# A change to a kernel

A Trainium2 kernel in raw Bass. Each change is traced through the code before it is run; then its result is given, and at the end why.

## The inputs

From the reference program:

~~~python
kernel_name = 'mk_prb_d1_jaxref_r8_66ae17'
_drawn_inputs = setup_inputs
def setup_inputs(seed: int=0):
    np.random.seed(seed)
    _w = jnp.asarray
    def _L0_attn_setup():
        import jax, jax.numpy as jnp
        import numpy as np
        HIDDEN = 256
        HEADS = 16
        HEAD_DIM = HIDDEN // HEADS
        NEG = -10000000000.0
        key = jax.random.key(seed)
        k1, k2, k3 = jax.random.split(key, 3)
        x = jax.random.normal(k1, (2, 256, HIDDEN), dtype=jnp.float32)
        w_qkv = jax.random.normal(k2, (HIDDEN, 3 * HIDDEN), dtype=jnp.float32) / np.sqrt(HIDDEN)
        w_out = jax.random.normal(k3, (HIDDEN, HIDDEN), dtype=jnp.float32) / np.sqrt(HIDDEN)
        return {'x': x, 'w_qkv': w_qkv, 'w_out': w_out}
    _L0_attn_in = _L0_attn_setup()
    def _L0_ffn_setup():
        import jax, jax.numpy as jnp
        import numpy as np
        BF16 = jnp.bfloat16
        E4M3 = jnp.float8_e4m3fn
        FEATURES = 256
        HIDDEN = 1024
        B, S = (4, 256)
        def _qdot(x, w, out_dtype=BF16):
            return jnp.dot(x.astype(E4M3), w.astype(E4M3), preferred_element_type=out_dtype)
        key = jax.random.key(seed)
        k1, k2, k3 = jax.random.split(key, 3)
        x = jax.random.normal(k1, (B, S, FEATURES), dtype=BF16)
        w_gating = jax.random.normal(k2, (2, FEATURES, HIDDEN), dtype=jnp.float32) / np.sqrt(FEATURES)
        w_linear = jax.random.normal(k3, (HIDDEN, FEATURES), dtype=jnp.float32) / np.sqrt(HIDDEN)
        return {'x': x, 'w_gating': w_gating, 'w_linear': w_linear}
    _L0_ffn_in = _L0_ffn_setup()
    _d = {'L0_attn_x': _L0_attn_in['x'], 'L0_attn_w_qkv': _L0_attn_in['w_qkv'], 'L0_attn_w_out': _L0_attn_in['w_out'], 'L0_ffn_w_gating': _L0_ffn_in['w_gating'], 'L0_ffn_w_linear': _L0_ffn_in['w_linear']}
    _x0 = _d['L0_attn_x']
    _d['L0_attn_x'] = jax.random.normal(jax.random.fold_in(jax.random.key(seed), 1), (16, 256, 256), dtype=_x0.dtype)
    del _x0
    return _d
def setup_inputs(seed=0):
    import zlib
    import numpy as np
    out = dict(_drawn_inputs(seed))
    spreads = {}
    factors = {}
    for name, (base, spread) in spreads.items():
        noise = np.random.default_rng([zlib.crc32(name.encode()), seed]).standard_normal(out[name].shape)
        drawn = base * np.exp(spread * noise) if base else spread * noise
        out[name] = jnp.asarray(drawn.astype(out[name].dtype))
    for name, factor in factors.items():
        out[name] = (out[name] * factor).astype(out[name].dtype)
    return out
~~~

## The kernel

This version passes the check below. Parts that the changes do not touch are left out, as marked.

~~~python
from contextlib import ExitStack
import concourse.bass as bass
from concourse import mybir
F32 = mybir.dt.float32
F32R = mybir.dt.float32r
BF16 = mybir.dt.bfloat16
FP8 = mybir.dt.float8e4
ALU = mybir.AluOpType
ACT = mybir.ActivationFunctionType
AXIS_X = mybir.AxisListType.X
P = 128
EPS = 1e-5
MASKED = -1e30
def attention_ffn(nc, x, w_qkv, w_out, w_gating, w_linear, out):
    B, S, D = x.shape
    H = 16
    DH = D // H
    HID = w_linear.shape[0]
    KD = D // P
    TILES = B * S // P
    CT = 4
    C = CT * P
    CHUNKS = TILES // CT
    J = HID // P
    QT = S // P
    HG = 4
    PAIRS = H // 2
    UNITS = 6
    NB = 4
    ROW = P // 2 - 1
    WARM_UP = 30
    Q_SCALE = DH ** -0.5
    QLO, QHI, KHI, KLO = range(4)
    x_tiles = x.rearrange("b (t p) d -> p (b t) d", p=P)
    out_tiles = out.rearrange("b (t p) d -> b p t d", p=P)
    xt_store = nc.dram_tensor("xt_store", (B, P, 2 * KD, S), F32, kind="Internal").ap()
    ctx = ExitStack()
    with ctx:
        def sb(name, shape, dt):
            return ctx.enter_context(nc.sbuf_tensor(name, shape, dt))
        def sem(name):
            return ctx.enter_context(nc.semaphore(name))
        xres = sb("xres", [P, TILES, D], F32)
# ... lines 44 to 48 left out
        wq_part = sb("wq_part", [P, 2, KD, 4 * D], F32R)
# ... lines 50 to 53 left out
        def xt_home(c):
            return stack[NB - 1][:, 0:PAIRS // 2, :, :].rearrange("p (a k h) z s -> p a k (h z s)", a=2, k=KD) if c == 1 else xt_part
# ... lines 56 to 66 left out
        ident = sb("ident", [P, P], F32)
# ... lines 68 to 70 left out
        xs = [sb(f"xs{i}", [P, 2, KD, S], F32R) for i in range(2)]
        qk_part = sb("qk_part", [P, 2, 4, S], F32R)
        v_aug = [sb(f"v_aug{i}", [P, QT, H, 2 * DH], F32) for i in range(3)]
        row_max = sb("row_max", [P, 2, QT, H], F32)
        neg_max = [sb(f"neg_max{i}", [PAIRS, S], F32R) for i in range(2)]
        qk_raw = w_raw[:, 1, :].rearrange("p (g a s) -> p g a s", g=2, a=2)
# ... lines 77 to 80 left out
        ot_part = xt_part[:, :, :, 0:S]
        ps = ctx.enter_context(nc.psum_tensor("ps", [P, 8, 512], F32))
        max_ps, exp_ps, pv_ps, misc = ps[:, 0:3, :], ps[:, 3:5, :], ps[:, 5, :], ps[:, 6:8, :]
        gate_ps, up_ps = [max_ps[:, 0, :], max_ps[:, 1, :]], [max_ps[:, 2, :], pv_ps]
        down_ps = [exp_ps[:, 0, :], exp_ps[:, 1, :]]
        def xt_ps(c, k):
            return exp_ps[:, k, :] if c == 0 else misc[:, k, :]
# ... lines 88 to 98 left out
        xs_in = [sem(f"xs_in{i}") for i in range(2)]
        qk_ready = [sem(f"qk_ready{i}") for i in range(2)]
# ... lines 101 to 103 left out
        v_ready, v_done = sem("v_ready"), sem("v_done")
        stacked = [sem(f"stacked{i}") for i in range(2)]
        max_ready, max_done = sem("max_ready"), sem("max_done")
        qk_copied = [sem(f"qk_copied{i}") for i in range(2)]
        maxt_ready = [sem(f"maxt_ready{i}") for i in range(2)]
        neg_done = [sem(f"neg_done{i}") for i in range(2)]
# ... lines 110 to 113 left out
        den_done, o_norm_done = sem("den_done"), sem("o_norm_done")
        ot_ready, ot_hi, ot_lo, ot_used = sem("ot_ready"), sem("ot_hi"), sem("ot_lo"), sem("ot_used")
        y_done = sem("y_done")
        y_stored = [sem(f"y_stored{i}") for i in range(2)]
        ot_lo_last, out_ready, y_last = sem("ot_lo_last"), sem("out_ready"), sem("y_last")
        def exp_banks(b, n):
            return max_ps[:, 0:2, :] if b == B - 1 and n in (2, 4) else exp_ps
        def pv_bank(b, c):
            return max_ps[:, 2, :] if b == B - 1 and c == 0 else pv_ps
        def maxt_bank(b, c):
            return misc[:, 1, :] if b == B - 1 else misc[:, 1 - c, :]
        def y_bank(b, t):
            return exp_ps[:, t, 0:D] if b == B - 1 else misc[:, 0, t * D:(t + 1) * D]
        block = ctx.enter_context(nc.Block())
        def at(c, n):
            return isinstance(c, int) and c == n
        def by_head(w, which):
            return w.rearrange("p (g j u d) -> p g u d j", g=2, u=2, d=DH) if which < 2 else w
        def by_row(w, which):
            return w.rearrange("p (g u d j) -> p g u d j", g=2, u=2, d=DH) if which < 2 else w
        def settled(eng):
            eng.nop(nofuse=True)
        def has(b):
            return 0 <= b < B
        @block.sync
        def _(sp):
            def load_x(c, n, done):
                sp.dma_start(xres[:, c * CT:(c + n) * CT, :], x_tiles[:, c * CT:(c + n) * CT, :]).then_inc(done, 16)
# ... lines 142 to 144 left out
            def load_wg(i):
                half = slice(i * HID // 2, (i + 1) * HID // 2)
                sp.dma_start(wg_raw[:, :, :, half].rearrange("p g k n -> p (g k) n"),
                             w_gating.rearrange("g (k p) n -> p (g k) n", p=P)[:, :, half]).then_inc(wg_in[i], 16)
# ... lines 149 to 154 left out
            def store_xt(c):
                sp.wait_ge(xt_lo, KD * (c + 1))
                for i in range(C // S):
                    sp.dma_start(xt_store[bass.ds(c * (C // S) + i, 1)].rearrange("b p k s -> (b p) k s"),
                                 xt_home(c)[:, :, :, i * S:(i + 1) * S].rearrange("p a k s -> p (a k) s").bitcast(F32)
                                 ).then_inc(xt_stored, 16)
# ... lines 161 to 179 left out
            def load_xs(b):
                if b >= 2:
                    sp.wait_ge(v_ready, b - 1)
                if b == 2:
                    sp.wait_ge(xt_stored, 16 * B)
                sp.dma_start(xs[b % 2][:, :, :, :].rearrange("p a k s -> p (a k) s").bitcast(F32),
                             xt_store[b]).then_inc(xs_in[b % 2], 16)
            def fill_stack(b, g):
                sp.wait_ge(qk_lo[g], b + 1)
                if b >= NB:
                    sp.wait_ge(exp_ready, UNITS * (b - NB) + 3 * (g + 1))
                half = slice(4 * g, 4 * g + 4)
                for slot, parts in enumerate((slice(QHI, KLO), slice(QHI, KLO + 1, 2), slice(QLO, KLO, 2))):
                    sp.dma_start(stack[b % NB][slot:P:4, half, :, :].bitcast(F32),
                                 qk_part[:, g, parts, :].bitcast(F32)).then_inc(stacked[g], 16)
            def place_max(b, c):
                sp.wait_ge(neg_done[c], b + 1)
                sp.dma_start(stack[b % NB][ROW:P:64, 4 * c:4 * c + 4, 0, :].bitcast(F32),
                             neg_max[c][:, :].bitcast(F32)).then_inc(neg_in[c], 16)
            def store_y(b):
                if b == B - 1:
                    for t in range(QT):
                        sp.wait_ge(y_last, t + 1)
                        sp.dma_start(out_tiles[b][:, t, :], y[b % 2][:, t, :]).then_inc(y_stored[b % 2], 16)
                else:
                    sp.wait_ge(y_done, b + 1)
                    sp.dma_start(out_tiles[b], y[b % 2][:, :, :]).then_inc(y_stored[b % 2], 16)
# ... lines 207 to 217 left out
            for s in range(B + 5):
# ... lines 219 to 223 left out
                    fill_stack(s + 1, 0)
                if s == 0:
                    place_max(0, 0)
                if has(s + 3):
                    load_xs(s + 3)
                if has(s - 4):
                    store_y(s - 4)
                if s >= 1 and has(s):
                    place_max(s, 0)
            for i in range(2):
                sp.wait_ge(y_stored[i], 16 * (B // 2 + i * (QT - 1)))
        @block.gpsimd
        def _(pool):
            chain = [0]
            def link(ins):
                chain[0] += 1
                ins.then_inc(const_step, 1)
                pool.wait_ge(const_step, chain[0])
# ... lines 242 to 248 left out
            def find_rstd(c):
                pool.wait_ge(stats_done, c + 1)
                settled(pool)
                nc.gpsimd.tensor_scalar(var_eps[:], mean_var[:, :, 1], EPS, None, ALU.add).then_inc(eps_added, 1)
                pool.wait_ge(eps_added, c + 1)
                nc.gpsimd.tensor_tensor(rstd[:], var_eps[:], minus_half[:], ALU.pow).then_inc(rstd_done, 1)
# ... lines 255 to 258 left out
            def add_ffn(c, i):
                pool.wait_ge(ffn_done, 2 * c + i + 1)
                t = c * CT + 2 * i
                nc.gpsimd.tensor_tensor(xres[:, t:t + 2, :], xres[:, t:t + 2, :], ffn[:, i], ALU.add).then_inc(residual_done, 1)
            def split_qk(b, g):
                pool.wait_ge(qk_hi[g], b + 1)
                nc.gpsimd.tensor_tensor(qk_part[:, g, QLO:KLO + 1:3, :], qk_raw[:, g, :, :], qk_part[:, g, QHI:KLO, :].bitcast(F32),
                                        ALU.subtract).then_inc(qk_lo[g], 1)
# ... lines 267 to 285 left out
            add_ffn(CHUNKS - 1, 1)
            def mask(b, n):
                pool.wait_ge(exp_done, UNITS * b + n + 1)
                width = P if n % 3 == 0 else 2 * P
                diag = arena[:, n, :, :].rearrange("p e (h q) -> p (e h) q", q=width)[:, :, 0:P]
                nc.gpsimd.affine_select(diag, diag, pattern=[[0, 1024 // width], [1, P]], compare_op=ALU.is_ge, fill=0.0,
                                        base=0, channel_multiplier=-1).then_inc(p_masked[n // 3], 1)
            def split_ot(b, c):
                pool.wait_ge(ot_hi, 2 * b + c + 1)
                nc.gpsimd.tensor_tensor(ot_part[:, 1, c, :], ot_raw[:, c, :], ot_part[:, 0, c, :].bitcast(F32),
                                        ALU.subtract).then_inc(ot_lo, 1)
            for s in range(B):
                if has(s - 2):
                    mask(s - 2, 5)
                if has(s - 3):
                    split_ot(s - 3, 1)
                if s >= 1 and has(s + 1):
                    split_qk(s + 1, 0)
                if has(s - 1):
                    mask(s - 1, 1)
                    mask(s - 1, 2)
                if s >= 1 and has(s + 1):
                    split_qk(s + 1, 1)
                if has(s - 1):
                    mask(s - 1, 3)
                    mask(s - 1, 4)
                if has(s - 2):
                    split_ot(s - 2, 0)
                if s < B - 1:
                    mask(s, 0)
            mask(B - 2, 5)
            split_ot(B - 3, 1)
            for n in range(3):
                mask(B - 1, n)
            split_ot(B - 2, 0)
# ... lines 321 to 325 left out
        def _(dve):
            def tile(c, i):
                return xres[:, bass.ds(c * CT + i, 1), :].rearrange("p a d -> p (a d)")
            def find_stats(c, i):
                if at(c, 0) and i % 2 == 0:
                    dve.wait_ge(x0_in[i // 2], 16)
                elif i == 0:
                    dve.wait_ge(x_in[c - 1], 16)
                ins = nc.vector.bn_stats(stats[:, i, :], tile(c, i))
                if i == CT - 1:
                    ins.then_inc(stats_step, 1)
            def aggregate(c):
                dve.wait_ge(stats_step, c + 1)
                settled(dve)
                for i in range(CT):
                    last = nc.vector.bn_aggr(mean_var[:, i, :], stats[:, i, :])
                last.then_inc(stats_done, 1)
# ... lines 343 to 351 left out
            def split_xt(c, k):
                dve.wait_ge(xt_hi, KD * c + k + 1)
                nc.vector.tensor_tensor(xt_home(c)[:, 1, k, :], xt_ps(c, k), xt_home(c)[:, 0, k, :].bitcast(F32),
                                        ALU.subtract).then_inc(xt_lo, 1)
# ... lines 356 to 368 left out
            def split_wq(i, k):
                cols = slice(i * D, (i + 1) * D)
                dve.wait_ge(wq_hi_done, KD * i + k + 1)
                nc.vector.tensor_tensor(by_row(wq_part[:, 1, k, cols], i), by_head(w_raw[:, k, cols], i),
                                        by_row(wq_part[:, 0, k, cols].bitcast(F32), i), ALU.subtract).then_inc(wq_split, 1)
            def activate(c, j):
                dve.wait_ge(gelu_done, J * c + j + 1)
                dve.wait_ge(up_ready, J * c + j + 1)
                if c >= 2 and j == 0:
                    dve.wait_ge(down_ready, 2 * (c - 1))
                nc.vector.tensor_tensor(act8[c % 2][:, j, :], up_ps[j % 2], gate[:, j % 2, :], ALU.mult, saturate=False).then_inc(act_done, 1)
# ... lines 380 to 428 left out
            def find_max(b, n):
                dve.wait_ge(max_ready, UNITS * b + n + 1)
                if n == 0 and b >= 2:
                    dve.wait_ge(maxt_ready[1], b - 1)
                heads, qt = (4, 0) if n % 3 == 0 else (2, 1)
                width = 512 // heads
                j0 = n // 3 * 4 + (n % 3 - 1) * 2 if qt else n // 3 * 4
                for u in range(2):
                    place = (2 * (UNITS * b + n) + u) % 3
                    for i in range(heads):
                        col = PAIRS * (n // 3) + 4 * u + j0 % 4 + i
                        last = nc.vector.tensor_tensor_reduce(
                            masked[:, place, i * width:(i + 1) * width], max_ps[:, place, i * width:(i + 1) * width],
                            causal[:, 1 - qt:2, :].rearrange("p a k -> p (a k)"), 1.0, -3e38,
                            ALU.add, ALU.max, row_max[:, b % 2, qt, col:col + 1])
                    last.then_inc(max_done, 1)
            def o_to_rows(b, c):
                dve.wait_ge(pv_ready, 2 * b + c + 1)
                nc.vector.transpose(pv_bank(b, c), pv_bank(b, c)).then_inc(o_by_q_done, 1)
            def normalize_o(b, c):
                done = 2 * b + c + 1
                o = pv_bank(b, c).rearrange("p (k e) -> p k e", e=2 * DH)
                dve.wait_ge(o_by_q_done, done)
                nc.vector.reciprocal(r_den[:, :], o[:, :, DH]).then_inc(den_done, 1)
                dve.wait_ge(den_done, done)
                nc.vector.tensor_tensor(o_norm[:, :].rearrange("p (k u d) -> p u k d", u=2, d=DH),
                                        o.rearrange("p (u k) e -> p u k e", u=2)[:, :, :, 0:DH],
                                        r_den[:, :].rearrange("p (u k) -> p u k", u=2).unsqueeze(3).broadcast_to([P, 2, S // 32, DH]),
                                        ALU.mult).then_inc(o_norm_done, 1)
                dve.wait_ge(o_norm_done, done)
                if b >= 1:
                    dve.wait_ge(ot_lo, done - 2)
                nc.vector.transpose(ot_raw[:, c, :], o_norm[:, :]).then_inc(ot_ready, 1)
            def add_x(b):
                dve.wait_ge(ot_used, 2 * b + 2)
                if b >= 2:
                    dve.wait_ge(y_stored[b % 2], 16 * (b // 2))
                nc.vector.tensor_tensor(y[b % 2][:, :, :], misc[:, 0, :].rearrange("p (t d) -> p t d", t=QT),
                                        xres[:, b * QT:(b + 1) * QT, :], ALU.add).then_inc(y_done, 1)
            for s in range(B):
                if has(s - 1):
                    find_max(s - 1, 5)
                if has(s - 2):
                    o_to_rows(s - 2, 0)
                if has(s):
                    find_max(s, 0)
                    find_max(s, 1)
                if has(s - 2):
                    normalize_o(s - 2, 0)
                if has(s):
                    find_max(s, 2)
                if has(s - 2):
                    o_to_rows(s - 2, 1)
                if has(s):
                    find_max(s, 3)
                    find_max(s, 4)
                if has(s - 2):
                    normalize_o(s - 2, 1)
                if has(s - 3):
                    add_x(s - 3)
            find_max(B - 1, 5)
            o_to_rows(B - 2, 0)
            normalize_o(B - 2, 0)
            add_x(B - 3)
# ... lines 493 to 498 left out
            dve.wait_ge(ot_hi, 2 * B)
            nc.vector.tensor_tensor(ot_part[:, 1, 1, :], ot_raw[:, 1, :], ot_part[:, 0, 1, :].bitcast(F32), ALU.subtract).then_inc(ot_lo_last, 1)
            dve.wait_ge(y_stored[1], 16 * (B // 2 - 1))
            for t in range(QT):
                dve.wait_ge(out_ready, t + 1)
                nc.vector.tensor_tensor(y[1][:, t, :], y_bank(B - 1, t), xres[:, (B - 1) * QT + t, :], ALU.add).then_inc(y_last, 1)
        @block.scalar
        def _(act):
            def cast_xt(c, k):
                act.wait_ge(xt_ready, KD * c + k + 1)
                nc.scalar.copy(x8[c % 2][:, k, :], xt_ps(c, k), saturate=False).then_inc(x8_done, 1)
            def round_xt(c, k):
                if c >= 2 and k == 0:
                    act.wait_ge(xt_stored, 16 * (C // S) * c)
                nc.scalar.copy(xt_home(c)[:, 0, k, :], xt_ps(c, k)).then_inc(xt_hi, 1)
            def gelu(c, j):
                act.wait_ge(gate_ready, J * c + j + 1)
                if c >= 1 or j >= 2:
                    act.wait_ge(act_done, J * c + j - 1)
                nc.scalar.activation(gate[:, j % 2, :], gate_ps[j % 2], ACT.Gelu_apprx_tanh).then_inc(gelu_done, 1)
            def copy_ffn(c, i):
                act.wait_ge(down_ready, 2 * c + i + 1)
                if c >= 1:
                    act.wait_ge(residual_done, 2 * c + i - 1)
                nc.scalar.copy(ffn[:, i], down_ps[i].rearrange("p (t d) -> p t d", t=2)).then_inc(ffn_done, 1)
            def round_wq(i, k):
                if i == k == 0:
                    act.wait_ge(wq_scaled, 1)
                cols = slice(i * D, (i + 1) * D)
                nc.scalar.copy(by_row(wq_part[:, 0, k, cols], i), by_head(w_raw[:, k, cols], i)).then_inc(wq_hi_done, 1)
            def copy_qk(b, g):
                act.wait_ge(qk_ready[g], b + 1)
                if b >= 1:
                    act.wait_ge(qk_lo[g], b)
                nc.scalar.copy(qk_raw[:, g, :, :], misc[:, 1, :].rearrange("p (a s) -> p a s", a=2)).then_inc(qk_copied[g], 1)
            def round_qk(b, g):
                act.wait_ge(qk_copied[g], b + 1)
                if b >= 1:
                    act.wait_ge(stacked[g], 48 * b)
                nc.scalar.copy(qk_part[:, g, QHI:KLO, :], qk_raw[:, g, :, :]).then_inc(qk_hi[g], 1)
            def evacuate_v(b):
                act.wait_ge(v_ready, b + 1)
                if b < 3:
                    act.wait_ge(v_ones, 3)
                else:
                    act.wait_ge(pv_ready, 2 * (b - 2))
                nc.scalar.copy(v_aug[b % 3][:, :, :, 0:DH], misc[:, 0, :].rearrange("p (t h d) -> p t h d", t=QT, h=H)).then_inc(v_done, 1)
            def negate_max(b, c):
                act.wait_ge(maxt_ready[c], b + 1)
                if b >= 1:
                    act.wait_ge(neg_in[c], 16 * b)
                nc.scalar.mul(neg_max[c][:, :], maxt_bank(b, c)[0:PAIRS, 0:S], -1.0).then_inc(neg_done[c], 1)
            def exponent(b, n):
                act.wait_ge(exp_ready, UNITS * b + n + 1)
                if b >= 1 and n % 3 == 0:
                    act.wait_ge(pv_ready, 2 * (b - 1) + n // 3 + 1)
                nc.scalar.activation(arena[:, n, :, :], exp_banks(b, n), ACT.Exp).then_inc(exp_done, 1)
            def round_ot(b, c):
                act.wait_ge(ot_ready, 2 * b + c + 1)
                if b == 0:
                    act.wait_ge(xt_stored, 16 * B)
                else:
                    act.wait_ge(ot_used, 2 * b + c - 1)
                nc.scalar.copy(ot_part[:, 0, c, :], ot_raw[:, c, :]).then_inc(ot_hi, 1)
# ... lines 563 to 624 left out
            exponent(1, 0)
            round_qk(3, 0)
            for s in range(2, B):
                if has(s - 1):
                    negate_max(s - 1, 1)
                    exponent(s - 1, 1)
                if has(s - 3):
                    round_ot(s - 3, 1)
                if has(s + 1):
                    copy_qk(s + 1, 1)
                if has(s - 1):
                    exponent(s - 1, 2)
                if has(s + 1):
                    evacuate_v(s + 1)
                if has(s - 1):
                    exponent(s - 1, 3)
                if has(s):
                    negate_max(s, 0)
                if has(s - 2):
                    round_ot(s - 2, 0)
                if has(s - 1):
                    exponent(s - 1, 4)
                if has(s + 1):
                    round_qk(s + 1, 1)
                if has(s - 1):
                    exponent(s - 1, 5)
                if has(s + 2):
                    copy_qk(s + 2, 0)
                if s < B - 1:
# ... lines 654 to 668 left out
        def _(pe):
            def transpose_x(c, k):
                if k == 0:
                    pe.wait_ge(xn_done, c + 1)
                if c >= 2:
                    pe.wait_ge(xt_lo, KD * (c - 1) + k + 1)
                for i in range(CT):
                    last = nc.tensor.transpose(xt_ps(c, k)[:, i * P:(i + 1) * P], xn[:, i, k * P:(k + 1) * P], ident[:])
                last.then_inc(xt_ready, 1)
            def keep_warm(n, bank):
                for i in range(n):
                    nc.tensor.transpose(bank[:, 0:P], ident[:], ident[:])
# ... lines 681 to 714 left out
            TERMS = [(a, z, kt) for a, z in ((0, 0), (0, 1), (1, 0)) for kt in range(KD)]
            def project_qk(b, u):
                if u == 0:
                    pe.wait_ge(xs_in[b % 2], 16 * (b // 2 + 1))
                for s in range(2):
                    col = s * D + u * P
                    for i, (a, z, kt) in enumerate(TERMS):
                        last = nc.tensor.matmul(misc[:, 1, s * S:(s + 1) * S], wq_part[:, a, kt, col:col + P],
                                                xs[b % 2][:, z, kt, :], start=(i == 0), stop=(i == len(TERMS) - 1))
                last.then_inc(qk_ready[u], 1)
            def project_v(b):
                for t in range(QT):
                    for i, (a, z, kt) in enumerate(TERMS):
                        last = nc.tensor.matmul(misc[:, 0, t * D:(t + 1) * D], xs[b % 2][:, z, kt, t * P:(t + 1) * P],
                                                wq_part[:, a, kt, 2 * D:3 * D], start=(i == 0), stop=(i == len(TERMS) - 1))
                last.then_inc(v_ready, 1)
# ... lines 731 to 736 left out
            for c in range(CHUNKS):
                for j in range(J):
# ... lines 739 to 748 left out
                    if c == CHUNKS - 1:
# ... lines 750 to 755 left out
                        if j == 2:
                            pe.wait_ge(qk_copied[0], 1)
                            project_qk(0, 1)
                        if j == 3:
                            pe.wait_ge(qk_copied[1], 1)
                            project_qk(1, 0)
                        if j == 5:
                            pe.wait_ge(qk_copied[0], 2)
                            project_qk(1, 1)
            def max_scores(b, n):
                unit = UNITS * b + n
                st = stack[b % NB]
                if n % 3 == 0:
                    pe.wait_ge(stacked[n // 3], 48 * (b + 1))
                if 2 * unit - 1 >= 1:
                    pe.wait_ge(max_done, 2 * unit - 1)
                heads, qt = (4, 0) if n % 3 == 0 else (2, 1)
                width = 512 // heads
                j0 = n // 3 * 4 + (n % 3 - 1) * 2 if qt else n // 3 * 4
                for i in range(heads):
                    for u in range(2):
                        rows = slice(64 * u, 64 * u + ROW)
                        last = nc.tensor.matmul(max_ps[:, (2 * unit + u) % 3, i * width:(i + 1) * width],
                                                st[rows, j0 + i, 0, qt * P:(qt + 1) * P], st[rows, j0 + i, 1, 0:width],
                                                start=True, stop=True)
                last.then_inc(max_ready, 1)
            def exp_scores(b, n):
                unit = UNITS * b + n
                st = stack[b % NB]
                if n % 3 == 0:
                    pe.wait_ge(neg_in[n // 3], 16 * (b + 1))
                if unit == 0:
                    pe.wait_ge(ffn_done, 2 * CHUNKS)
                if b == B - 1 and n in (2, 4):
                    pe.wait_ge(max_done, 2 * UNITS * B)
                    if n == 4:
                        pe.wait_ge(exp_done, unit - 1)
                elif b == B - 1 and n in (3, 5):
                    pe.wait_ge(exp_done, unit - 1)
                elif unit >= 1:
                    pe.wait_ge(exp_done, unit)
                heads, kt = (4, 1) if n % 3 == 0 else (2, 0)
                width = 512 // heads
                j0 = n // 3 * 4 if kt else n // 3 * 4 + (n % 3 - 1) * 2
                for i in range(heads):
                    for u in range(2):
                        rows = slice(64 * u, 64 * u + ROW + 1)
                        last = nc.tensor.matmul(exp_banks(b, n)[:, u, i * width:(i + 1) * width],
                                                st[rows, j0 + i, 1, kt * P:(kt + 1) * P], st[rows, j0 + i, 0, kt * P:S],
                                                start=True, stop=True)
                last.then_inc(exp_ready, 1)
            def times_v(b, c):
                va = v_aug[b % 3]
                pe.wait_ge(p_masked[c], 3 * (b + 1))
                if c == 0:
                    pe.wait_ge(v_done, b + 1)
                if b == B - 1:
                    pe.wait_ge(*((max_done, 2 * UNITS * B) if c == 0 else (o_norm_done, 2 * b)))
                elif 2 * b + c >= 1:
                    pe.wait_ge(o_norm_done, 2 * b + c)
                for u in range(2):
                    for kt in range(QT):
                        for i in range(HG):
                            if kt == 0:
                                cols = arena[:, 3 * c + 1 + i // 2, u, i % 2 * S:(i % 2 + 1) * S]
                            else:
                                cols = arena[:, 3 * c, u, i * P:(i + 1) * P]
                            last = nc.tensor.matmul(pv_bank(b, c)[32 * i:32 * i + 32, u * S + kt * P:(u + 1) * S],
                                                    va[:, kt, 2 * (HG * c + i) + u, :], cols,
                                                    start=(kt == 0), stop=(kt == QT - 1), tile_position=(0, 32 * i),
                                                    skip_group_check=True)
                last.then_inc(pv_ready, 1)
            def transpose_max(b, c):
                pe.wait_ge(max_done, 2 * UNITS * b + UNITS * (c + 1))
                for t in range(QT):
                    last = nc.tensor.transpose(maxt_bank(b, c)[0:PAIRS, t * P:(t + 1) * P],
                                               row_max[:, b % 2, t, PAIRS * c:PAIRS * (c + 1)], ident[:])
                last.then_inc(maxt_ready[c], 1)
            def project_out(b, c):
                if 2 * b + c < 2 * B - 1:
                    pe.wait_ge(ot_lo, 2 * b + c + 1)
                else:
                    pe.wait_ge(ot_lo_last, 1)
                for t in range(QT):
                    first = c == 0 and (t == 0 or b == B - 1)
                    for i, (a, z) in enumerate(((0, 0), (0, 1), (1, 0))):
                        last = nc.tensor.matmul(y_bank(b, t), ot_part[:, z, c, t * P:(t + 1) * P],
                                                wq_part[:, a, c, 3 * D:4 * D], start=(first and i == 0), stop=(c == 1 and i == 2),
                                                skip_group_check=True)
                    if b == B - 1 and c == 1:
                        last.then_inc(out_ready, 1)
                if not (b == B - 1 and c == 1):
                    last.then_inc(ot_used, 1)
            pe.wait_ge(gelu_done, J * CHUNKS)
            for n in range(4):
                max_scores(0, n)
                down(CHUNKS - 1, 2 * n)
                down(CHUNKS - 1, 2 * n + 1)
            pe.wait_ge(qk_copied[1], 2)
            transpose_max(0, 0)
            max_scores(0, 4)
            pe.wait_ge(v_done, 1)
            project_v(1)
            max_scores(0, 5)
# ... lines 860 to 874 left out
            exp_scores(0, 3)
            pe.wait_ge(qk_copied[1], 3)
            transpose_max(1, 0)
            max_scores(1, 4)
            exp_scores(0, 4)
            pe.wait_ge(neg_done[0], 2)
            project_qk(3, 0)
            max_scores(1, 5)
            exp_scores(0, 5)
            times_v(0, 0)
            for s in range(2, B):
                if has(s - 1):
                    exp_scores(s - 1, 0)
                if has(s):
                    max_scores(s, 0)
                if has(s - 1):
                    pe.wait_ge(*((y_done, s - 3) if s >= 4 else (v_done, s + 1)))
                    transpose_max(s - 1, 1)
                if has(s + 1):
                    pe.wait_ge(qk_copied[0], s + 2)
                    project_qk(s + 1, 1)
                if has(s):
                    max_scores(s, 1)
                if has(s - 1):
                    exp_scores(s - 1, 1)
                if has(s + 1):
                    pe.wait_ge(neg_done[1], s)
                    project_v(s + 1)
                if has(s - 1):
                    exp_scores(s - 1, 2)
                if has(s):
                    max_scores(s, 2)
                if has(s - 2):
                    times_v(s - 2, 1)
                if has(s - 1):
                    exp_scores(s - 1, 3)
                if has(s):
                    max_scores(s, 3)
                    pe.wait_ge(qk_copied[1], min(s + 2, B))
                    transpose_max(s, 0)
                if has(s - 3):
                    pe.wait_ge(*((v_done, s + 2) if has(s + 1) else (neg_done[1], s) if has(s - 1) else (y_done, s - 3)))
                    project_out(s - 3, 0)
                if has(s - 1):
                    exp_scores(s - 1, 4)
                if has(s):
                    max_scores(s, 4)
                if has(s - 3):
                    project_out(s - 3, 1)
                if has(s + 2):
                    pe.wait_ge(neg_done[0], s + 1)
                    project_qk(s + 2, 0)
                if has(s - 1):
                    exp_scores(s - 1, 5)
                if has(s):
                    max_scores(s, 5)
                if has(s - 1):
                    times_v(s - 1, 0)
            exp_scores(B - 1, 0)
            pe.wait_ge(y_done, B - 3)
            project_out(B - 3, 0)
            pe.wait_ge(neg_done[0], B)
            transpose_max(B - 1, 1)
            project_out(B - 3, 1)
            exp_scores(B - 1, 1)
# ... lines 940 to 943 left out
            times_v(B - 1, 0)
            pe.wait_ge(y_done, B - 2)
            project_out(B - 2, 0)
            keep_warm(4, misc[:, 1, :])
# ... lines 948 to 953 left out
_INS = ["L0_attn_x", "L0_attn_w_qkv", "L0_attn_w_out", "L0_ffn_w_gating", "L0_ffn_w_linear"]
_OUTS = [((16, 256, 256), "float32")]
def kernel(**inputs):
# ... lines 957 to 962 left out
    for name in _INS:
        a = _np.ascontiguousarray(inputs[name])
        arrays[f"in_{name}_dram"] = a
        args.append(nc.dram_tensor(f"in_{name}_dram", a.shape, _mybir.dt.from_np(a.dtype), kind="ExternalInput").ap())
    for i, (shape, dtype) in enumerate(_OUTS):
        dt = _mybir.dt.from_np(_np.dtype(dtype))
        args.append(nc.dram_tensor(f"out_{i}_dram", shape, dt, kind="ExternalOutput").ap())
# ... lines 970 to 974 left out
~~~

## The check

Each version is built for the chip and then run in the instruction-level simulator with its race detector on. The run must end, and the outputs must be finite and agree with the reference within bounds. A version can fail by a data race, a semaphore race, a deadlock, NaN or inf, wrong values, a read of memory that it has not written, or a refusal by the build. The simulator fills memory that was never written with NaN and refuses most reads of bytes that still belong to an earlier tile.

## Change 1, to the kernel above

~~~diff
--- before.py
+++ after.py
@@ -114,16 +114,47 @@
         den_done, o_norm_done = sem("den_done"), sem("o_norm_done")
         ot_ready, ot_hi, ot_lo, ot_used = sem("ot_ready"), sem("ot_hi"), sem("ot_lo"), sem("ot_used")
         y_done = sem("y_done")
+        qk_half = [sem(f"qk_half{i}") for i in range(2)]
+        maxt_half = [sem(f"maxt_half{i}") for i in range(2)]
+        v_half, out_half = sem("v_half"), sem("out_half")
         y_stored = [sem(f"y_stored{i}") for i in range(2)]
         ot_lo_last, out_ready, y_last = sem("ot_lo_last"), sem("out_ready"), sem("y_last")
         def exp_banks(b, n):
             return max_ps[:, 0:2, :] if b == B - 1 and n in (2, 4) else exp_ps
         def pv_bank(b, c):
             return max_ps[:, 2, :] if b == B - 1 and c == 0 else pv_ps
+        def by_halves(b, c):
+            return b >= 2 and (b, c) != (B - 1, 1) or (b, c) == (1, 1)
+        turns = [("max", b, n, u) for b in range(2) for n in range(UNITS) for u in range(2)]
+        for b in range(2, B):
+            for n in range(UNITS):
+                turns += [("max", b, n, 0), ("max", b, n, 1)]
+                if n == 1:
+                    turns.append(("turned", b - 1, 1, 0))
+                if n == 3:
+                    turns.append(("turned", b, 0, 0))
+        turn = {k: i for i, k in enumerate(turns)}
+        def max_bank(b, n, u):
+            return turn["max", b, n, u] % 3
         def maxt_bank(b, c):
+            if by_halves(b, c):
+                return max_ps[:, turn["turned", b, c, 0] % 3, :]
             return misc[:, 1, :] if b == B - 1 else misc[:, 1 - c, :]
-        def y_bank(b, t):
-            return exp_ps[:, t, 0:D] if b == B - 1 else misc[:, 0, t * D:(t + 1) * D]
+        def wait_for_turn(eng, key):
+            if turn[key] >= 3:
+                kind, b, n, u = turns[turn[key] - 3]
+                if kind == "max":
+                    eng.wait_ge(max_done, 2 * (UNITS * b + n) + u + 1)
+                else:
+                    eng.wait_ge(neg_done[n], b + 1)
+        def qk_bank(b, g):
+            return misc[:, :, 0:S] if b > 3 or (b, g) == (3, 1) else misc[:, 1, :].rearrange("p (a s) -> p a s", a=2)
+        def v_bank(b):
+            return misc[:, :, 0:D] if b >= 3 else misc[:, 0, :].rearrange("p (t d) -> p t d", t=QT)
+        def y_banks(b):
+            if b == B - 1:
+                return exp_ps[:, :, 0:D]
+            return misc[:, :, 0:D] if b < B - 3 else misc[:, 0, :].rearrange("p (t d) -> p t d", t=QT)
         block = ctx.enter_context(nc.Block())
         def at(c, n):
             return isinstance(c, int) and c == n
@@ -224,12 +255,12 @@
                     fill_stack(s + 1, 0)
                 if s == 0:
                     place_max(0, 0)
-                if has(s + 3):
-                    load_xs(s + 3)
                 if has(s - 4):
                     store_y(s - 4)
                 if s >= 1 and has(s):
                     place_max(s, 0)
+                if has(s + 3):
+                    load_xs(s + 3)
             for i in range(2):
                 sp.wait_ge(y_stored[i], 16 * (B // 2 + i * (QT - 1)))
         @block.gpsimd
@@ -294,27 +325,18 @@
                 pool.wait_ge(ot_hi, 2 * b + c + 1)
                 nc.gpsimd.tensor_tensor(ot_part[:, 1, c, :], ot_raw[:, c, :], ot_part[:, 0, c, :].bitcast(F32),
                                         ALU.subtract).then_inc(ot_lo, 1)
-            for s in range(B):
-                if has(s - 2):
-                    mask(s - 2, 5)
-                if has(s - 3):
-                    split_ot(s - 3, 1)
-                if s >= 1 and has(s + 1):
+            for s in range(1, B):
+                if has(s + 1):
                     split_qk(s + 1, 0)
-                if has(s - 1):
-                    mask(s - 1, 1)
-                    mask(s - 1, 2)
-                if s >= 1 and has(s + 1):
-                    split_qk(s + 1, 1)
-                if has(s - 1):
-                    mask(s - 1, 3)
-                    mask(s - 1, 4)
+                for n in range(5):
+                    mask(s - 1, n)
                 if has(s - 2):
                     split_ot(s - 2, 0)
-                if s < B - 1:
-                    mask(s, 0)
-            mask(B - 2, 5)
-            split_ot(B - 3, 1)
+                mask(s - 1, 5)
+                if has(s + 1):
+                    split_qk(s + 1, 1)
+                if has(s - 2):
+                    split_ot(s - 2, 1)
             for n in range(3):
                 mask(B - 1, n)
             split_ot(B - 2, 0)
@@ -434,7 +456,7 @@
                 width = 512 // heads
                 j0 = n // 3 * 4 + (n % 3 - 1) * 2 if qt else n // 3 * 4
                 for u in range(2):
-                    place = (2 * (UNITS * b + n) + u) % 3
+                    place = max_bank(b, n, u)
                     for i in range(heads):
                         col = PAIRS * (n // 3) + 4 * u + j0 % 4 + i
                         last = nc.vector.tensor_tensor_reduce(
@@ -463,29 +485,26 @@
                 dve.wait_ge(ot_used, 2 * b + 2)
                 if b >= 2:
                     dve.wait_ge(y_stored[b % 2], 16 * (b // 2))
-                nc.vector.tensor_tensor(y[b % 2][:, :, :], misc[:, 0, :].rearrange("p (t d) -> p t d", t=QT),
+                nc.vector.tensor_tensor(y[b % 2][:, :, :], y_banks(b),
                                         xres[:, b * QT:(b + 1) * QT, :], ALU.add).then_inc(y_done, 1)
             for s in range(B):
+                if has(s - 2):
+                    o_to_rows(s - 2, 0)
                 if has(s - 1):
                     find_max(s - 1, 5)
-                if has(s - 2):
-                    o_to_rows(s - 2, 0)
-                if has(s):
-                    find_max(s, 0)
-                    find_max(s, 1)
+                find_max(s, 0)
                 if has(s - 2):
                     normalize_o(s - 2, 0)
-                if has(s):
-                    find_max(s, 2)
+                find_max(s, 1)
                 if has(s - 2):
                     o_to_rows(s - 2, 1)
-                if has(s):
-                    find_max(s, 3)
-                    find_max(s, 4)
+                find_max(s, 2)
+                find_max(s, 3)
                 if has(s - 2):
                     normalize_o(s - 2, 1)
                 if has(s - 3):
                     add_x(s - 3)
+                find_max(s, 4)
             find_max(B - 1, 5)
             o_to_rows(B - 2, 0)
             normalize_o(B - 2, 0)
@@ -501,7 +520,7 @@
             dve.wait_ge(y_stored[1], 16 * (B // 2 - 1))
             for t in range(QT):
                 dve.wait_ge(out_ready, t + 1)
-                nc.vector.tensor_tensor(y[1][:, t, :], y_bank(B - 1, t), xres[:, (B - 1) * QT + t, :], ALU.add).then_inc(y_last, 1)
+                nc.vector.tensor_tensor(y[1][:, t, :], y_banks(B - 1)[:, t, :], xres[:, (B - 1) * QT + t, :], ALU.add).then_inc(y_last, 1)
         @block.scalar
         def _(act):
             def cast_xt(c, k):
@@ -530,7 +549,7 @@
                 act.wait_ge(qk_ready[g], b + 1)
                 if b >= 1:
                     act.wait_ge(qk_lo[g], b)
-                nc.scalar.copy(qk_raw[:, g, :, :], misc[:, 1, :].rearrange("p (a s) -> p a s", a=2)).then_inc(qk_copied[g], 1)
+                nc.scalar.copy(qk_raw[:, g, :, :], qk_bank(b, g)).then_inc(qk_copied[g], 1)
             def round_qk(b, g):
                 act.wait_ge(qk_copied[g], b + 1)
                 if b >= 1:
@@ -542,7 +561,7 @@
                     act.wait_ge(v_ones, 3)
                 else:
                     act.wait_ge(pv_ready, 2 * (b - 2))
-                nc.scalar.copy(v_aug[b % 3][:, :, :, 0:DH], misc[:, 0, :].rearrange("p (t h d) -> p t h d", t=QT, h=H)).then_inc(v_done, 1)
+                nc.scalar.copy(v_aug[b % 3][:, :, :, 0:DH], v_bank(b).rearrange("p t (h d) -> p t h d", h=H)).then_inc(v_done, 1)
             def negate_max(b, c):
                 act.wait_ge(maxt_ready[c], b + 1)
                 if b >= 1:
@@ -625,29 +644,21 @@
             exponent(1, 0)
             round_qk(3, 0)
             for s in range(2, B):
-                if has(s - 1):
-                    negate_max(s - 1, 1)
-                    exponent(s - 1, 1)
+                if has(s + 1):
+                    copy_qk(s + 1, 1)
+                negate_max(s - 1, 1)
                 if has(s - 3):
                     round_ot(s - 3, 1)
-                if has(s + 1):
-                    copy_qk(s + 1, 1)
-                if has(s - 1):
-                    exponent(s - 1, 2)
+                exponent(s - 1, 1)
+                exponent(s - 1, 2)
                 if has(s + 1):
                     evacuate_v(s + 1)
-                if has(s - 1):
-                    exponent(s - 1, 3)
-                if has(s):
-                    negate_max(s, 0)
-                if has(s - 2):
-                    round_ot(s - 2, 0)
-                if has(s - 1):
-                    exponent(s - 1, 4)
-                if has(s + 1):
                     round_qk(s + 1, 1)
-                if has(s - 1):
-                    exponent(s - 1, 5)
+                exponent(s - 1, 3)
+                negate_max(s, 0)
+                round_ot(s - 2, 0)
+                exponent(s - 1, 4)
+                exponent(s - 1, 5)
                 if has(s + 2):
                     copy_qk(s + 2, 0)
                 if s < B - 1:
@@ -763,19 +774,18 @@
                             pe.wait_ge(qk_copied[0], 2)
                             project_qk(1, 1)
             def max_scores(b, n):
-                unit = UNITS * b + n
                 st = stack[b % NB]
                 if n % 3 == 0:
                     pe.wait_ge(stacked[n // 3], 48 * (b + 1))
-                if 2 * unit - 1 >= 1:
-                    pe.wait_ge(max_done, 2 * unit - 1)
+                for u in range(2):
+                    wait_for_turn(pe, ("max", b, n, u))
                 heads, qt = (4, 0) if n % 3 == 0 else (2, 1)
                 width = 512 // heads
                 j0 = n // 3 * 4 + (n % 3 - 1) * 2 if qt else n // 3 * 4
                 for i in range(heads):
                     for u in range(2):
                         rows = slice(64 * u, 64 * u + ROW)
-                        last = nc.tensor.matmul(max_ps[:, (2 * unit + u) % 3, i * width:(i + 1) * width],
+                        last = nc.tensor.matmul(max_ps[:, max_bank(b, n, u), i * width:(i + 1) * width],
                                                 st[rows, j0 + i, 0, qt * P:(qt + 1) * P], st[rows, j0 + i, 1, 0:width],
                                                 start=True, stop=True)
                 last.then_inc(max_ready, 1)
@@ -839,13 +849,62 @@
                 for t in range(QT):
                     first = c == 0 and (t == 0 or b == B - 1)
                     for i, (a, z) in enumerate(((0, 0), (0, 1), (1, 0))):
-                        last = nc.tensor.matmul(y_bank(b, t), ot_part[:, z, c, t * P:(t + 1) * P],
+                        last = nc.tensor.matmul(y_banks(b)[:, t, :], ot_part[:, z, c, t * P:(t + 1) * P],
                                                 wq_part[:, a, c, 3 * D:4 * D], start=(first and i == 0), stop=(c == 1 and i == 2),
                                                 skip_group_check=True)
                     if b == B - 1 and c == 1:
                         last.then_inc(out_ready, 1)
                 if not (b == B - 1 and c == 1):
                     last.then_inc(ot_used, 1)
+            def rows_of(r):
+                return slice(64 * r, 64 * r + 64)
+            def pass_qk(b, u, second):
+                if second:
+                    pe.wait_ge(qk_half[u], b - 3 + u)
+                elif u == 0:
+                    pe.wait_ge(xs_in[b % 2], 16 * (b // 2 + 1))
+                for i, (a, z, kt) in enumerate(TERMS):
+                    for r in range(2):
+                        s = 1 - r if second else r
+                        col = s * D + u * P
+                        last = nc.tensor.matmul(misc[:, s, 0:S], wq_part[rows_of(r), a, kt, col:col + P],
+                                                xs[b % 2][rows_of(r), z, kt, :], start=(i == 0 and not second),
+                                                stop=(i == len(TERMS) - 1 and second), skip_group_check=True)
+                last.then_inc(qk_ready[u] if second else qk_half[u], 1)
+            def pass_v(b, second):
+                if second:
+                    pe.wait_ge(v_half, b - 2)
+                for i, (a, z, kt) in enumerate(TERMS):
+                    for r in range(2):
+                        t = 1 - r if second else r
+                        last = nc.tensor.matmul(misc[:, t, 0:D], xs[b % 2][rows_of(r), z, kt, t * P:(t + 1) * P],
+                                                wq_part[rows_of(r), a, kt, 2 * D:3 * D], start=(i == 0 and not second),
+                                                stop=(i == len(TERMS) - 1 and second), skip_group_check=True)
+                last.then_inc(v_ready if second else v_half, 1)
+            def pass_out(b, c, swapped):
+                second = swapped == (c == 0)
+                if second:
+                    pe.wait_ge(out_half, 2 * b + c + 1)
+                else:
+                    pe.wait_ge(ot_lo, 2 * b + c + 1)
+                for i, (a, z) in enumerate(((0, 0), (0, 1), (1, 0))):
+                    for r in range(2):
+                        t = 1 - r if swapped else r
+                        last = nc.tensor.matmul(misc[:, t, 0:D], ot_part[rows_of(r), z, c, t * P:(t + 1) * P],
+                                                wq_part[rows_of(r), a, c, 3 * D:4 * D], start=(c == 0 and i == 0 and not swapped),
+                                                stop=(c == 1 and i == 2 and not swapped), skip_group_check=True)
+                last.then_inc(ot_used if second else out_half, 1)
+            def pass_max(b, c, r):
+                if r == 0:
+                    pe.wait_ge(max_done, 2 * UNITS * b + UNITS * (c + 1))
+                    wait_for_turn(pe, ("turned", b, c, 0))
+                else:
+                    pe.wait_ge(maxt_half[c], b - 1 + c)
+                for t in range(QT):
+                    q = t * P + 64 * r
+                    last = nc.tensor.transpose(maxt_bank(b, c)[0:PAIRS, q:q + 64],
+                                               row_max[rows_of(r), b % 2, t, PAIRS * c:PAIRS * (c + 1)], ident[rows_of(r), rows_of(r)])
+                last.then_inc(maxt_ready[c] if r else maxt_half[c], 1)
             pe.wait_ge(gelu_done, J * CHUNKS)
             for n in range(4):
                 max_scores(0, n)
@@ -883,57 +942,50 @@
             exp_scores(0, 5)
             times_v(0, 0)
             for s in range(2, B):
-                if has(s - 1):
-                    exp_scores(s - 1, 0)
-                if has(s):
-                    max_scores(s, 0)
-                if has(s - 1):
-                    pe.wait_ge(*((y_done, s - 3) if s >= 4 else (v_done, s + 1)))
-                    transpose_max(s - 1, 1)
+                if s >= 3 and has(s + 1):
+                    pass_qk(s + 1, 0, True)
+                max_scores(s, 0)
+                exp_scores(s - 1, 0)
                 if has(s + 1):
                     pe.wait_ge(qk_copied[0], s + 2)
-                    project_qk(s + 1, 1)
-                if has(s):
-                    max_scores(s, 1)
-                if has(s - 1):
-                    exp_scores(s - 1, 1)
+                    pass_qk(s + 1, 1, False)
+                max_scores(s, 1)
                 if has(s + 1):
-                    pe.wait_ge(neg_done[1], s)
-                    project_v(s + 1)
-                if has(s - 1):
-                    exp_scores(s - 1, 2)
-                if has(s):
-                    max_scores(s, 2)
-                if has(s - 2):
-                    times_v(s - 2, 1)
-                if has(s - 1):
-                    exp_scores(s - 1, 3)
-                if has(s):
-                    max_scores(s, 3)
-                    pe.wait_ge(qk_copied[1], min(s + 2, B))
-                    transpose_max(s, 0)
+                    pass_qk(s + 1, 1, True)
+                pass_max(s - 1, 1, 0)
+                exp_scores(s - 1, 1)
+                pass_max(s - 1, 1, 1)
+                times_v(s - 2, 1)
+                if has(s + 1):
+                    pe.wait_ge(qk_copied[1], s + 2)
+                    pass_v(s + 1, False)
+                max_scores(s, 2)
+                exp_scores(s - 1, 2)
+                if has(s + 1):
+                    pass_v(s + 1, True)
+                max_scores(s, 3)
+                pass_max(s, 0, 0)
                 if has(s - 3):
-                    pe.wait_ge(*((v_done, s + 2) if has(s + 1) else (neg_done[1], s) if has(s - 1) else (y_done, s - 3)))
-                    project_out(s - 3, 0)
-                if has(s - 1):
-                    exp_scores(s - 1, 4)
-                if has(s):
-                    max_scores(s, 4)
+                    pe.wait_ge(*((v_done, s + 2) if has(s + 1) else (y_done, s - 3)))
+                    pass_out(s - 3, 0, False)
+                exp_scores(s - 1, 3)
                 if has(s - 3):
-                    project_out(s - 3, 1)
+                    pass_out(s - 3, 0, True)
+                    pass_out(s - 3, 1, True)
+                pass_max(s, 0, 1)
+                max_scores(s, 4)
+                if has(s - 3):
+                    pass_out(s - 3, 1, False)
+                exp_scores(s - 1, 4)
+                times_v(s - 1, 0)
                 if has(s + 2):
-                    pe.wait_ge(neg_done[0], s + 1)
-                    project_qk(s + 2, 0)
-                if has(s - 1):
-                    exp_scores(s - 1, 5)
-                if has(s):
-                    max_scores(s, 5)
-                if has(s - 1):
-                    times_v(s - 1, 0)
+                    pe.wait_ge(*((y_done, s - 2) if has(s - 3) else (v_done, s + 2)))
+                    pass_qk(s + 2, 0, False)
+                max_scores(s, 5)
+                exp_scores(s - 1, 5)
             exp_scores(B - 1, 0)
             pe.wait_ge(y_done, B - 3)
             project_out(B - 3, 0)
-            pe.wait_ge(neg_done[0], B)
             transpose_max(B - 1, 1)
             project_out(B - 3, 1)
             exp_scores(B - 1, 1)
~~~

### Trace

1. Hunks in order.
   - Setup: new semaphores `qk_half`, `maxt_half`, `v_half`, `out_half`; a `turns` table rotates the three `max_ps` banks among max scores and turned maxima; `qk_bank`, `v_bank`, `y_banks` spread results over both `misc` banks.
   - sync: `load_xs(s + 3)` moves after `place_max(s, 0)`.
   - gpsimd: masks and splits reordered.
   - vector: `place = max_bank(...)`, `y_banks`, new order.
   - scalar: new source views, new order.
   - tensor: `wait_for_turn`, 64-row passes `pass_qk`, `pass_v`, `pass_out`, `pass_max`, a new loop; `pe.wait_ge(neg_done[0], B)` removed.

2. Turn table. B=16. For b=0,1 the turn is 2·(6b+n)+u, as before. From b=2 each batch has 14 turns: n0 at 0,1; n1 at 2,3; turned(b-1,1) at 4; n2 at 5,6; n3 at 7,8; turned(b,0) at 9; n4 at 10,11; n5 at 12,13. The tensor loop issues in that order, with both halves of a `pass_max` before the next `max_scores`. At b=2, n=0 the turns are 24 and 25; predecessors are 21=(1,4,1) and 22=(1,5,0), so the waits are `max_done` 22 and 23. Turn 7 waits on turn 4 by `neg_done[1] >= s`; turn 12 waits on turn 9 by `neg_done[0] >= s+1`. Each bank is released by its actual reader. For b<2, u=1 gives the old 2·unit-1.

3. Keys: `by_halves(1,1)` uses ("turned",1,1,0), added at b=2; (14,1) and (15,0) come at b=15. (15,1) stays in `misc[:, 1, :]`. All lookups exist.

4. Half counts. `pass_qk(b,1,False)` starts at b=3, and its second pass waits b-2=1. `pass_qk(b,0,False)` starts at b=4 and waits b-3=1. `v_half` at b=3 waits 1. `maxt_half[1]` at (1,1) waits 1; `maxt_half[0]` at (2,0) waits 1. In `pass_out`, (c0,False) and (c1,True) are first passes incrementing `out_half`; (c0,True) and (c1,False) wait 2b+1 and 2b+2. All agree.

5. Can two row tiles write one bank at once? In a first pass of `pass_qk` and `pass_v`, and of `pass_out` at c=0, r=0 writes bank 0 and r=1 bank 1; the second swaps them after a completion semaphore. The Trainium skill states that matmuls complete in program order, so the last matmul's increment covers the pass. (c0,True) to (c1,True) keeps the same assignment. `pass_max` r=1 reuses r=0's bank only after `maxt_half`. `exp_scores` keeps u in its own bank. Closed.

6. Accumulation bits. `start=(i == 0 and not second)` fires once in each bank; the swapped pass adds. Does another start hit `misc` between the halves? Between `pass_qk(s+2,0,False)` and its second pass stand only `max_scores` and `exp_scores`; between the `pass_v` halves the same; between the `pass_out` passes also `pass_max`, in `max_ps`. By the skill's PSUM page the first start clears the whole bank, but only one group lives in each. `project_out(13)` puts two t groups in one bank with start only at t=0, as the idiom requires.

7. Both-bank reuse of `misc`. `pass_qk(s+1,1,False)` waits `qk_copied[0]` s+2; `pass_v` waits `qk_copied[1]` s+2; `pass_out` waits `v_done` s+2, or at s=15 `y_done` 12. `pass_qk(s+2,0,False)` waits `y_done` s-2, or at s=2 `v_done` 4. At s=2, `pass_qk(3,1,False)` newly writes bank 0, which held V(2), while the old `v_done` 3 wait is gone. It waits for `copy_qk(3,0)`; `exp_scores(1,0)` before it waits `exp_done` 6. ScalarE is strict FIFO, so either covers `evacuate_v(2)` if that was issued earlier. The scalar prologue is left out; nothing printed shows the reverse, and the loop's own pattern puts the V copy before both.

8. Removed `neg_done[0]` B wait: (15,0) now lies in `max_ps`. Bank `misc` 1 was last used by output 12, and `y_done` 13 is awaited before `transpose_max(15,1)`. The last batch's exp banks in `max_ps` follow `exp_scores(15,0)`, whose `neg_in[0]` 256 implies that `negate_max(15,0)` is done. Closed.

9. Deadlock, middle step s. Vector's first `o_to_rows(s-2,0)` needs `times_v(s-2,0)`, issued in tensor step s-1 before `max_scores(s-1,5)`. That needs masks 0..2 and `normalize_o(s-3,1)`, both earlier. `max_scores(s,0)` needs `find_max(s-1,5)`, next on vector.
   - `copy_qk(s+1,1)` needs `split_qk(s,1)`, at the end of gpsimd step s-1 behind `mask(s-2,5)`. That exponent ends batch s-2's unit work, in scalar step s-1, and needs only earlier tensor work.
   - `negate_max(s-1,1)` follows the second `pass_max`. `round_ot(s-3,1)` then frees `split_ot(s-3,1)`, which `normalize_o(s-2,1)` and `pass_out(s-3,1,True)` need.
   - `find_max(s,2)` stands behind `times_v(s-2,1)`, whose `o_norm_done` comes from `normalize_o(s-2,0)`. No cycle.

10. Second half of the step. `evacuate_v` follows exponent 2, and `pass_v(...,True)` follows `exp_scores` 2. `round_qk(s+1,1)`, now earlier, needs `fill_stack(s,1)`; its line is among the omitted ones, but `max_scores(s,3)` needs it in this step anyway. `negate_max(s,0)` needs `pass_max(s,0,1)`, behind `pass_out(s-3,1,True)`, whose `ot_lo` is available. `round_ot(s-2,0)` needs `ot_used` 2(s-3)+1, from the swapped c0 pass. `add_x(s-3)` needs `ot_used` 2(s-3)+2, issued before `times_v(s-1,0)`; `max_scores(s,5)` comes after it and needs `find_max(s,4)`, which follows `add_x`. Closed.

11. sync: `place_max(s,0)` does not depend on `load_xs(s+3)`, since xs(s+3) is first read near the end of tensor step s+1. Its `v_ready` s+2 wait protects the overwritten xs(s+1), all of whose readers were issued before V(s+1) ended.

12. First and last trips on gpsimd: s=1 masks (0,0..5), s=15 masks (14,0..5), then (15,0..2). Each `p_masked` reaches 3(b+1). `split_ot(13,1)` is inside s=15, and `split_ot(14,0)` follows. Nothing is duplicated or lost.

13. Operand legality. Turned: in [64,8], identity [64,64], both at partition 64r, out [8,64]. Matmuls have K=64 at partition 0 or 64, N=256, one bank each. Views `misc[:, :, 0:D]` are [P,2,256], matching `qk_raw`, `v_aug` and `y`. Vector has one PSUM input in `add_x`. `y_banks(13)` and `(14)` agree between `project_out` and `add_x`. Closed.

14. Forecast: no fault found. The riskiest new access is `pass_qk(3,1,False)` into `misc` bank 0 over V(2), held by `pe.wait_ge(qk_copied[0], s + 2)` with FIFO scalar order. Next is the row-tile swap, closed by the half semaphores. A pass is expected, with residual risk in omitted prologue orders.

Verdict before the run: it passes the check (chance of passing: 80 in 100).

### Result

The version passed the check.

## Why change 1 passed

A near version failed with a data race:

~~~text
PsumBankConflict: PSUM bank conflict (core 0): PE WRITE(ps) and the earlier PE WRITE(ps) both use PSUM bank 7, partitions 0-31, and nothing orders them: the earlier instruction is PE instruction #884 and engine PE is only synchronized with PE instructions through #864. PSUM collision: two Tensor Engine matmuls from different row tiles (stationary operands at SBUF partitions 64 and 0, tiling mode 64x128) write the same PSUM bank quadrant (partitions 0-127 and 0-127) without ordering. The PE array runs different row tiles of one tiling mode concurrently; on trn2 this is NRT error 1004 (PSUM_COLLISION) at 4 or more fp32 columns per matmul and silently wrong sums at 1-2 columns.
[cut]
~~~

From that version to this one:

~~~diff
--- before.py
+++ after.py
@@ -115,4 +115,7 @@
         ot_ready, ot_hi, ot_lo, ot_used = sem("ot_ready"), sem("ot_hi"), sem("ot_lo"), sem("ot_used")
         y_done = sem("y_done")
+        qk_half = [sem(f"qk_half{i}") for i in range(2)]
+        maxt_half = [sem(f"maxt_half{i}") for i in range(2)]
+        v_half, out_half = sem("v_half"), sem("out_half")
         y_stored = [sem(f"y_stored{i}") for i in range(2)]
         ot_lo_last, out_ready, y_last = sem("ot_lo_last"), sem("out_ready"), sem("y_last")
@@ -857,5 +860,7 @@
                 return slice(64 * r, 64 * r + 64)
             def pass_qk(b, u, second):
-                if u == 0:
+                if second:
+                    pe.wait_ge(qk_half[u], b - 3 + u)
+                elif u == 0:
                     pe.wait_ge(xs_in[b % 2], 16 * (b // 2 + 1))
                 for i, (a, z, kt) in enumerate(TERMS):
@@ -866,7 +871,8 @@
                                                 xs[b % 2][rows_of(r), z, kt, :], start=(i == 0 and not second),
                                                 stop=(i == len(TERMS) - 1 and second), skip_group_check=True)
+                last.then_inc(qk_ready[u] if second else qk_half[u], 1)
+            def pass_v(b, second):
                 if second:
-                    last.then_inc(qk_ready[u], 1)
-            def pass_v(b, second):
+                    pe.wait_ge(v_half, b - 2)
                 for i, (a, z, kt) in enumerate(TERMS):
                     for r in range(2):
@@ -875,8 +881,11 @@
                                                 wq_part[rows_of(r), a, kt, 2 * D:3 * D], start=(i == 0 and not second),
                                                 stop=(i == len(TERMS) - 1 and second), skip_group_check=True)
+                last.then_inc(v_ready if second else v_half, 1)
+            def pass_out(b, c, swapped):
+                second = swapped == (c == 0)
                 if second:
-                    last.then_inc(v_ready, 1)
-            def pass_out(b, c, swapped):
-                pe.wait_ge(ot_lo, 2 * b + c + 1)
+                    pe.wait_ge(out_half, 2 * b + c + 1)
+                else:
+                    pe.wait_ge(ot_lo, 2 * b + c + 1)
                 for i, (a, z) in enumerate(((0, 0), (0, 1), (1, 0))):
                     for r in range(2):
@@ -885,16 +894,16 @@
                                                 wq_part[rows_of(r), a, c, 3 * D:4 * D], start=(c == 0 and i == 0 and not swapped),
                                                 stop=(c == 1 and i == 2 and not swapped), skip_group_check=True)
-                if swapped == (c == 0):
-                    last.then_inc(ot_used, 1)
+                last.then_inc(ot_used if second else out_half, 1)
             def pass_max(b, c, r):
                 if r == 0:
                     pe.wait_ge(max_done, 2 * UNITS * b + UNITS * (c + 1))
                     wait_for_turn(pe, ("turned", b, c, 0))
+                else:
+                    pe.wait_ge(maxt_half[c], b - 1 + c)
                 for t in range(QT):
                     q = t * P + 64 * r
                     last = nc.tensor.transpose(maxt_bank(b, c)[0:PAIRS, q:q + 64],
                                                row_max[rows_of(r), b % 2, t, PAIRS * c:PAIRS * (c + 1)], ident[rows_of(r), rows_of(r)])
-                if r == 1:
-                    last.then_inc(maxt_ready[c], 1)
+                last.then_inc(maxt_ready[c] if r else maxt_half[c], 1)
             pe.wait_ge(gelu_done, J * CHUNKS)
             for n in range(4):
~~~

The sharpest risk is the swap of 64-row tiles in `misc`. In the first `pass_qk`, r=0 writes `misc[:, 0]` and r=1 writes `misc[:, 1]`; in the second, `s = 1 - r` exchanges them. Row tile 0 then writes the bank that row tile 64 has just written, with only `max_scores` between for u=1, and `max_scores` and `exp_scores` for u=0.

`pe.wait_ge(qk_half[u], b - 3 + u)` orders this, fed by the increment on the first pass's last matmul. `v_half`, `out_half` and `maxt_half[c]` do the same for the other passes. The counts fit: `pass_qk(3,1,...)` waits 1, `pass_v(3,...)` waits 1, and `pass_out` waits 2b+1 and 2b+2.

The near version had no such waits. Its message names two PE writes into bank 7, which is `misc[:, 1, :]`, from row tiles at partitions 64 and 0: the earlier write was PE instruction #884, but PE was synchronized only through #864. The pair is likely the two halves of `pass_qk(3, 1, ...)`, the first swap in the loop; the message does not name it.

The deciding rule stands in the message and in the Trainium skill's PSUM page: different row tiles may not write one bank at the same time, and software must order them. In-order matmul completion lets one increment on the last matmul cover the whole pass. The chip was not run.

The trace in hindsight. The forecast was right. Step 5 decided it: it asked whether two row tiles can write one bank at once and closed the question with the half semaphores; step 4 supplied the counts. Recounted, the turn waits 22 and 23, the half waits of 1, `neg_in[0]` 256 and `y_done` 13 all hold. Step 7 on the copy of V(2), and step 10 on `fill_stack(s,1)`, rested partly on left-out lines. The pass settles that doubt about prologue order for the simulator only.

To carry over. When a matmul is split into 64-row tiles that swap PSUM banks between passes, check that a PE wait that covers the first pass's last matmul, or an explicit drain, stands before the swap; queue order alone does not order different row tiles of one tiling mode writing one bank quadrant.
